# GpSimd block products: where the first pairwise decay product of each quad is issued, plus semaphore setup tidy-up

A Trainium2 kernel in raw Bass, reviewed for correctness before it was run.

## The reference

~~~python
import numpy as np
import jax
import jax.numpy as jnp
def _softmax(x, axis=-1):
    return jax.nn.softmax(x, axis=axis)
def _gelu(x):
    return jax.nn.gelu(x, approximate=True)
def _silu(x):
    return jax.nn.silu(x)
def _sigmoid(x):
    return jax.nn.sigmoid(x)
def _layernorm(x, axis=-1, eps=1e-05):
    m = jnp.mean(x, axis=axis, keepdims=True)
    v = jnp.var(x, axis=axis, keepdims=True)
    return (x - m) / jnp.sqrt(v + eps)
def _scatter_add(tgt, idx, src, axis=0):
    return tgt.at[idx].add(src)
def _segment_sum(src, seg, n):
    return jax.ops.segment_sum(src, seg, n)
kernel_name = 'mk_seq_postln_d1_jaxref_r8_1320ba'
def setup_inputs(seed: int=0):
    np.random.seed(seed)
    _w = jnp.asarray
    def _L0_attn_setup():
        import jax, jax.numpy as jnp
        import numpy as np
        EPS_NORM = 1e-05
        EPS_L2 = 1e-06
        CHUNK = 128
        def _short_conv(x, w):
            K = w.shape[1]
            T = x.shape[1]
            xp = jnp.pad(x, ((0, 0), (K - 1, 0), (0, 0)))
            y = sum((xp[:, i:i + T, :] * w[:, i] for i in range(K)))
            return jax.nn.silu(y)
        def _l2norm(x):
            return x * jax.lax.rsqrt(jnp.sum(x * x, axis=-1, keepdims=True) + EPS_L2)
        def _kda_scan(q, k, v, gk, beta):
            B, T, H, Dk = q.shape
            Dv = v.shape[-1]
            NC = T // CHUNK
            def c4(x):
                return jnp.transpose(x.reshape(B, NC, CHUNK, H, x.shape[-1]), (1, 2, 0, 3, 4))
            qc, kc, vc, gc = (c4(q), c4(k), c4(v), c4(gk))
            bc = jnp.transpose(beta.reshape(B, NC, CHUNK, H), (1, 2, 0, 3))
            def step(S, inp):
                q_t, k_t, v_t, g_t, b_t = inp
                S = S * jnp.exp(g_t)[..., None]
                err = v_t - jnp.einsum('bhk,bhkv->bhv', k_t, S)
                S = S + b_t[..., None, None] * (k_t[..., None] * err[..., None, :])
                o_t = jnp.einsum('bhk,bhkv->bhv', q_t, S)
                return (S, o_t)
            @jax.checkpoint
            def chunk_fn(S, xs):
                return jax.lax.scan(step, S, xs)
            S0 = jnp.zeros((B, H, Dk, Dv), q.dtype)
            _, o = jax.lax.scan(chunk_fn, S0, (qc, kc, vc, gc, bc))
            return jnp.transpose(o.reshape(T, B, H, Dv), (1, 0, 2, 3))
        def _forward(hidden_states, q_w, k_w, v_w, q_conv_w, k_conv_w, v_conv_w, f_w1, f_w2, b_w, A_log, dt_bias, g_w1, g_w2, g_b2, o_norm_w, o_w):
            B, T, D = hidden_states.shape
            H = A_log.shape[0]
            Dv = o_norm_w.shape[0]
            Dk = q_w.shape[1] // H
            q = _short_conv(hidden_states @ q_w, q_conv_w).reshape(B, T, H, Dk)
            k = _short_conv(hidden_states @ k_w, k_conv_w).reshape(B, T, H, Dk)
            v = _short_conv(hidden_states @ v_w, v_conv_w).reshape(B, T, H, Dv)
            g = (hidden_states @ f_w1 @ f_w2).reshape(B, T, H, Dk)
            gk = -jnp.exp(A_log)[:, None] * jax.nn.softplus(g + dt_bias.reshape(H, Dk))
            beta = jax.nn.sigmoid(hidden_states @ b_w)
            q = _l2norm(q) * Dk ** (-0.5)
            k = _l2norm(k)
            o = _kda_scan(q, k, v, gk, beta)
            gate = (hidden_states @ g_w1 @ g_w2 + g_b2).reshape(B, T, H, Dv)
            o = o * jax.lax.rsqrt(jnp.mean(o * o, axis=-1, keepdims=True) + EPS_NORM) * o_norm_w
            o = o * jax.nn.sigmoid(gate)
            return o.reshape(B, T, H * Dv) @ o_w
        key = jax.random.key(seed)
        B, T, D = (2, 512, 256)
        H, Dk, Dv = (16, 128, 128)
        KD, VD = (H * Dk, H * Dv)
        Kc = 4
        ks = jax.random.split(key, 16)
        s = 0.02
        n = lambda kk, sh: jax.random.normal(kk, sh, jnp.float32) * s
        return dict(hidden_states=jax.random.normal(ks[0], (B, T, D), jnp.float32), q_w=n(ks[1], (D, KD)), k_w=n(ks[2], (D, KD)), v_w=n(ks[3], (D, VD)), q_conv_w=n(ks[4], (KD, Kc)), k_conv_w=n(ks[5], (KD, Kc)), v_conv_w=n(ks[6], (VD, Kc)), f_w1=n(ks[7], (D, Dv)), f_w2=n(ks[8], (Dv, KD)), b_w=n(ks[9], (D, H)), A_log=jnp.log(jax.random.uniform(ks[10], (H,), jnp.float32, 1.0, 16.0)), dt_bias=jnp.zeros((KD,), jnp.float32), g_w1=n(ks[11], (D, Dv)), g_w2=n(ks[12], (Dv, VD)), g_b2=jnp.zeros((VD,), jnp.float32), o_norm_w=jnp.ones((Dv,), jnp.float32), o_w=n(ks[13], (VD, D)))
    _L0_attn_in = _L0_attn_setup()
    def _L0_ffn_setup():
        import jax, jax.numpy as jnp
        import numpy as np
        TOPK = 2
        NORM_TOPK = True
        SCALE = 1.0
        EPS = 1e-09
        key = jax.random.key(seed)
        ks = jax.random.split(key, 9)
        h, i, E = (256, 128, 16)
        std = 0.02
        return {'x': jax.random.normal(ks[0], (1, 256, h), jnp.float32), 'Wr': jax.random.normal(ks[1], (E, h), jnp.float32) * std, 'bias': jnp.zeros((E,), jnp.float32), 'Wg': jax.random.normal(ks[2], (E, h, i), jnp.float32) * std, 'Wu': jax.random.normal(ks[3], (E, h, i), jnp.float32) * std, 'Wd': jax.random.normal(ks[4], (E, i, h), jnp.float32) * std, 'sWg': jax.random.normal(ks[5], (h, i), jnp.float32) * std, 'sWu': jax.random.normal(ks[6], (h, i), jnp.float32) * std, 'sWd': jax.random.normal(ks[7], (i, h), jnp.float32) * std}
    _L0_ffn_in = _L0_ffn_setup()
    _d = {'L0_attn_hidden_states': _L0_attn_in['hidden_states'], 'L0_attn_q_w': _L0_attn_in['q_w'], 'L0_attn_k_w': _L0_attn_in['k_w'], 'L0_attn_v_w': _L0_attn_in['v_w'], 'L0_attn_q_conv_w': _L0_attn_in['q_conv_w'], 'L0_attn_k_conv_w': _L0_attn_in['k_conv_w'], 'L0_attn_v_conv_w': _L0_attn_in['v_conv_w'], 'L0_attn_f_w1': _L0_attn_in['f_w1'], 'L0_attn_f_w2': _L0_attn_in['f_w2'], 'L0_attn_b_w': _L0_attn_in['b_w'], 'L0_attn_A_log': _L0_attn_in['A_log'], 'L0_attn_dt_bias': _L0_attn_in['dt_bias'], 'L0_attn_g_w1': _L0_attn_in['g_w1'], 'L0_attn_g_w2': _L0_attn_in['g_w2'], 'L0_attn_g_b2': _L0_attn_in['g_b2'], 'L0_attn_o_norm_w': _L0_attn_in['o_norm_w'], 'L0_attn_o_w': _L0_attn_in['o_w'], 'L0_ffn_Wr': _L0_ffn_in['Wr'], 'L0_ffn_bias': _L0_ffn_in['bias'], 'L0_ffn_Wg': _L0_ffn_in['Wg'], 'L0_ffn_Wu': _L0_ffn_in['Wu'], 'L0_ffn_Wd': _L0_ffn_in['Wd'], 'L0_ffn_sWg': _L0_ffn_in['sWg'], 'L0_ffn_sWu': _L0_ffn_in['sWu'], 'L0_ffn_sWd': _L0_ffn_in['sWd']}
    _x0 = _d['L0_attn_hidden_states']
    _d['L0_attn_hidden_states'] = jax.random.normal(jax.random.fold_in(jax.random.key(seed), 1), (4, 1024, 256), dtype=_x0.dtype)
    del _x0
    return _d
def reference(L0_attn_hidden_states, L0_attn_q_w, L0_attn_k_w, L0_attn_v_w, L0_attn_q_conv_w, L0_attn_k_conv_w, L0_attn_v_conv_w, L0_attn_f_w1, L0_attn_f_w2, L0_attn_b_w, L0_attn_A_log, L0_attn_dt_bias, L0_attn_g_w1, L0_attn_g_w2, L0_attn_g_b2, L0_attn_o_norm_w, L0_attn_o_w, L0_ffn_Wr, L0_ffn_bias, L0_ffn_Wg, L0_ffn_Wu, L0_ffn_Wd, L0_ffn_sWg, L0_ffn_sWu, L0_ffn_sWd):
    def _L0_attn_ref(hidden_states, q_w, k_w, v_w, q_conv_w, k_conv_w, v_conv_w, f_w1, f_w2, b_w, A_log, dt_bias, g_w1, g_w2, g_b2, o_norm_w, o_w):
        import jax, jax.numpy as jnp
        import numpy as np
        EPS_NORM = 1e-05
        EPS_L2 = 1e-06
        CHUNK = 128
        def _short_conv(x, w):
            K = w.shape[1]
            T = x.shape[1]
            xp = jnp.pad(x, ((0, 0), (K - 1, 0), (0, 0)))
            y = sum((xp[:, i:i + T, :] * w[:, i] for i in range(K)))
            return jax.nn.silu(y)
        def _l2norm(x):
            return x * jax.lax.rsqrt(jnp.sum(x * x, axis=-1, keepdims=True) + EPS_L2)
        def _kda_scan(q, k, v, gk, beta):
            B, T, H, Dk = q.shape
            Dv = v.shape[-1]
            NC = T // CHUNK
            def c4(x):
                return jnp.transpose(x.reshape(B, NC, CHUNK, H, x.shape[-1]), (1, 2, 0, 3, 4))
            qc, kc, vc, gc = (c4(q), c4(k), c4(v), c4(gk))
            bc = jnp.transpose(beta.reshape(B, NC, CHUNK, H), (1, 2, 0, 3))
            def step(S, inp):
                q_t, k_t, v_t, g_t, b_t = inp
                S = S * jnp.exp(g_t)[..., None]
                err = v_t - jnp.einsum('bhk,bhkv->bhv', k_t, S)
                S = S + b_t[..., None, None] * (k_t[..., None] * err[..., None, :])
                o_t = jnp.einsum('bhk,bhkv->bhv', q_t, S)
                return (S, o_t)
            @jax.checkpoint
            def chunk_fn(S, xs):
                return jax.lax.scan(step, S, xs)
            S0 = jnp.zeros((B, H, Dk, Dv), q.dtype)
            _, o = jax.lax.scan(chunk_fn, S0, (qc, kc, vc, gc, bc))
            return jnp.transpose(o.reshape(T, B, H, Dv), (1, 0, 2, 3))
        def _forward(hidden_states, q_w, k_w, v_w, q_conv_w, k_conv_w, v_conv_w, f_w1, f_w2, b_w, A_log, dt_bias, g_w1, g_w2, g_b2, o_norm_w, o_w):
            B, T, D = hidden_states.shape
            H = A_log.shape[0]
            Dv = o_norm_w.shape[0]
            Dk = q_w.shape[1] // H
            q = _short_conv(hidden_states @ q_w, q_conv_w).reshape(B, T, H, Dk)
            k = _short_conv(hidden_states @ k_w, k_conv_w).reshape(B, T, H, Dk)
            v = _short_conv(hidden_states @ v_w, v_conv_w).reshape(B, T, H, Dv)
            g = (hidden_states @ f_w1 @ f_w2).reshape(B, T, H, Dk)
            gk = -jnp.exp(A_log)[:, None] * jax.nn.softplus(g + dt_bias.reshape(H, Dk))
            beta = jax.nn.sigmoid(hidden_states @ b_w)
            q = _l2norm(q) * Dk ** (-0.5)
            k = _l2norm(k)
            o = _kda_scan(q, k, v, gk, beta)
            gate = (hidden_states @ g_w1 @ g_w2 + g_b2).reshape(B, T, H, Dv)
            o = o * jax.lax.rsqrt(jnp.mean(o * o, axis=-1, keepdims=True) + EPS_NORM) * o_norm_w
            o = o * jax.nn.sigmoid(gate)
            return o.reshape(B, T, H * Dv) @ o_w
        return _forward(hidden_states, q_w, k_w, v_w, q_conv_w, k_conv_w, v_conv_w, f_w1, f_w2, b_w, A_log, dt_bias, g_w1, g_w2, g_b2, o_norm_w, o_w)
    def _L0_ffn_ref(x, Wr, bias, Wg, Wu, Wd, sWg, sWu, sWd):
        import jax, jax.numpy as jnp
        import numpy as np
        TOPK = 2
        NORM_TOPK = True
        SCALE = 1.0
        EPS = 1e-09
        b, s, h = x.shape
        E = Wr.shape[0]
        xt = x.reshape(b * s, h)
        logits = xt @ Wr.T + bias
        probs = jax.nn.softmax(logits, axis=-1)
        topk_val, topk_idx = jax.lax.top_k(probs, TOPK)
        if NORM_TOPK:
            w = topk_val / (jnp.sum(topk_val, axis=-1, keepdims=True) + EPS)
        else:
            w = topk_val
        w = w * SCALE
        g = jnp.einsum('th,ehi->tei', xt, Wg)
        u = jnp.einsum('th,ehi->tei', xt, Wu)
        y = jnp.einsum('tei,eih->teh', jax.nn.silu(g) * u, Wd)
        oh = jax.nn.one_hot(topk_idx, E, dtype=x.dtype)
        routed = jnp.einsum('tke,tk,teh->th', oh, w, y)
        shared = jax.nn.silu(xt @ sWg) * (xt @ sWu) @ sWd
        return (routed + shared).reshape(b, s, h)
    x = L0_attn_hidden_states
    x = _layernorm(x + _L0_attn_ref(x, L0_attn_q_w, L0_attn_k_w, L0_attn_v_w, L0_attn_q_conv_w, L0_attn_k_conv_w, L0_attn_v_conv_w, L0_attn_f_w1, L0_attn_f_w2, L0_attn_b_w, L0_attn_A_log, L0_attn_dt_bias, L0_attn_g_w1, L0_attn_g_w2, L0_attn_g_b2, L0_attn_o_norm_w, L0_attn_o_w), axis=-1)
    x = _layernorm(x + _L0_ffn_ref(x, L0_ffn_Wr, L0_ffn_bias, L0_ffn_Wg, L0_ffn_Wu, L0_ffn_Wd, L0_ffn_sWg, L0_ffn_sWu, L0_ffn_sWd), axis=-1)
    return x
_drawn_inputs = setup_inputs
def setup_inputs(seed=0):
    import zlib
    import numpy as np
    out = dict(_drawn_inputs(seed))
    spreads = {'L0_attn_dt_bias': (0.0, 0.8),
     'L0_attn_g_b2': (0.0, 0.8),
     'L0_attn_o_norm_w': (1.0, 0.6),
     'L0_ffn_bias': (0.0, 0.8)}
    factors = {'L0_attn_q_w': 8.0,
     'L0_attn_k_w': 8.0,
     'L0_attn_v_w': 8.0,
     'L0_attn_q_conv_w': 8.0,
     'L0_attn_k_conv_w': 8.0,
     'L0_attn_v_conv_w': 8.0,
     'L0_attn_f_w1': 8.0,
     'L0_attn_f_w2': 8.0,
     'L0_attn_b_w': 8.0,
     'L0_attn_A_log': 8.0,
     'L0_attn_g_w1': 8.0,
     'L0_attn_g_w2': 8.0,
     'L0_attn_o_w': 8.0,
     'L0_ffn_Wr': 7.266,
     'L0_ffn_Wg': 6.737,
     'L0_ffn_Wu': 6.673,
     'L0_ffn_Wd': 6.668,
     'L0_ffn_sWg': 4.856,
     'L0_ffn_sWu': 4.753,
     'L0_ffn_sWd': 4.774}
    for name, (base, spread) in spreads.items():
        noise = np.random.default_rng([zlib.crc32(name.encode()), seed]).standard_normal(out[name].shape)
        drawn = base * np.exp(spread * noise) if base else spread * noise
        out[name] = jnp.asarray(drawn.astype(out[name].dtype))
    for name, factor in factors.items():
        out[name] = (out[name] * factor).astype(out[name].dtype)
    return out
~~~

## The kernel before

This version passed the check below.

Parts that the change does not touch are left out, as marked.

~~~python
from contextlib import ExitStack
import numpy as np
import concourse.bass as bass
from concourse import mybir
FP = mybir.dt.float32
U32 = mybir.dt.uint32
ALU = mybir.AluOpType
ACT = mybir.ActivationFunctionType
B, T, D = 4, 1024, 256
H, DK = 16, 128
P = 128
KT = D // P
NCH = T // P
TAPS = 4
HALO = TAPS - 1
W = P + HALO
LEVELS = 7
HALF = P // 2
PRIMED = 1
E = 16
I = 128
EPS_NORM, EPS_L2, EPS_TOPK, EPS_LN = 1e-5, 1e-6, 1e-9, 1e-5
def build(nc, a, out):
    ctx = ExitStack()
    with ctx:
        def sb(name, shape, dt=FP):
            return ctx.enter_context(nc.sbuf_tensor(name, shape, dt))
        def ps(name):
            return ctx.enter_context(nc.psum_tensor(name, [P, 512], FP))
        def sem(name):
            return ctx.enter_context(nc.semaphore(name))
        def sems(name, n):
            return [sem(f"{name}{k}") for k in range(n)]
        XT = KT * (NCH + 1) * B * W
        XF = NCH * B * P
        arena = sb("arena", [P, XT + 2 * XF])
        xT = arena[:, 0:XT].rearrange("p (k c b w) -> p k c b w", k=KT, c=NCH + 1, b=B)
        xf = arena[:, XT:XT + XF].rearrange("p (c n) -> p c n", c=NCH)
        xg = arena[:, XT + XF:XT + 2 * XF].rearrange("p (c n) -> p c n", c=NCH)
        wgu = arena[:, 0:KT * (E + 1) * 2 * I].rearrange("p (k e n) -> p k e n", k=KT, e=E + 1)
        wdn = arena[:, KT * (E + 1) * 2 * I:(KT * 2 * I + D) * (E + 1)].rearrange("p (e n) -> p e n", e=E + 1)
        acc = sb("acc", [P, NCH, B, D])
        ow = sb("ow", [P, H, D])
        wqkv = sb("wqkv", [P, 3, KT, DK])
        wf2 = sb("wf2", [P, DK])
        wg2 = sb("wg2", [P, DK])
        convw = sb("convw", [P, 3, H + 1, TAPS])
        dtb = sb("dtb", [P, H + 1])
        gb2h = sb("gb2h", [P, H + 1])
        negA = sb("negA", [P, H + 1])
        beta = sb("beta", [P, H + 1, NCH, B])
        onw = sb("onw", [P, 1])
        ident = sb("ident", [P, P])
        ones = sb("ones", [P, 1])
        keep = sb("keep", [P, NCH])
        mhalf = sb("mhalf", [P, 16])
        mask = sb("mask", [P, LEVELS, HALF])
        qkd = sb("qkd", [P, 4, B, P])
        pre = sb("pre", [P, 2, B, P])
        sq = sb("sq", [P, 2, B, P])
        fsp = sb("fsp", [P, 4, B, P])
        FQ = sb("FQ", [P, 2, B, P])
        KR = sb("KR", [P, B, P])
        PB = sb("PB", [P, B * (P - 1)])
        NT = sb("NT", [P, LEVELS, B, P])
        XL = sb("XL", [P, LEVELS, B, P])
        TM = sb("TM", [P, B, P])
        TT = sb("TT", [P, B, P])
        AT = sb("AT", [P, B, P])
        R = sb("R", [P, B, P])
        U = sb("U", [P, B, P])
        KRt = sb("KRt", [P, B, P])
        S = sb("S", [P, B, P])
        gt = sb("gt", [P, B, P])
        G = sb("G", [P, B, P])
        onesrow, alog = KRt[0:1, 0], KRt[0:1, 1, 0:H]
        nxt = sb("nxt", [P, 4, B])
        cur = sb("cur", [P, 4, B])
        qk = sb("qk", [P, B])
        ssum = sb("ssum", [P, 2, B])
        sinv = sb("sinv", [P, 2, B])
        rr = sb("rr", [P, 3, B])
        flatN = NT[:].rearrange("p l b n -> p (l b n)")
        flatZ = XL[:].rearrange("p l b n -> p (l b n)")
        xn = flatN[:, 0:1024].rearrange("p (b n) -> p b n", b=B)
        x1 = flatN[:, 1024:2048].rearrange("p (b n) -> p b n", b=B)
        x1T = flatN[:, 2048:3072].rearrange("p (k n) -> p k n", k=KT)
        yo = flatZ[:, 0:1024].rearrange("p (b n) -> p b n", b=B)
        yn = flatZ[:, 1024:2048].rearrange("p (b n) -> p b n", b=B)
        sg = [flatZ[:, 2048 + 512 * s:2560 + 512 * s].rearrange("p (b n) -> p b n", b=B) for s in range(2)]
        hT = [qkd[:, s] for s in range(2)]
        scrap = sb("scrap", [P, 1])
        stats = sb("stats", [P, B, 6])
        mv = sb("mv", [P, B, 2])
        rstd = sb("rstd", [P, B])
        wrn = G[0:E, 0:2].rearrange("p a n -> p (a n)")
        wrT = sb("wrT", [P, KT, E])
        rbias = sb("rbias", [P, E])
        logit = AT[:, 0, 0:B * E].rearrange("p (b e) -> p b e", b=B)
        nmax = sb("nmax", [P, B])
        den = sb("den", [P, 2, B])
        top, topi, topf = (AT[:, 2, 8 * B * x:8 * B * (x + 1)].rearrange("p (b n) -> p b n", b=B) for x in range(3))
        topi = topi.bitcast(U32)
        tsum = sb("tsum", [P, B])
        tw = sb("tw", [P, B, 2])
        iot = sb("iot", [P, E])
        wsel = AT[:, 1, 0:2 * B * E].rearrange("p (x b e) -> p x b e", x=2, b=B)
        wexp = sb("wexp", [P, E + 1, B])
        pj = ctx.enter_context(nc.psum_tensor("pj", [P, 2, 2, 512], FP))
        b4, b5, b6, b7 = ps("b4"), ps("b5"), ps("b6"), ps("b7")
        def quad(bank):
            return bank[:, 0:512].rearrange("p (b n) -> p b n", b=B)
        pair = [pj[:, n].rearrange("p a (x w) -> p (a x) w", x=2) for n in range(2)]
        xnat = pre[:].rearrange("p a b n -> p (a b n)").rearrange("p (b n) -> p b n", b=B)
        xs = fsp[:, 0:2].rearrange("p a b n -> p (a b n)")
        gu = [[quad(pj[:, n, x]) for x in range(2)] for n in range(2)]
        dn = [[bank[:].rearrange("p (b n) -> p b n", b=2) for bank in two] for two in ((b4, b5), (b6, b7))]
        x1t = pj[:, 1].rearrange("p k n -> p (k n)").rearrange("p (k n) -> p k n", k=KT)
        lgt = pj[:, 1, 0, 0:B * E].rearrange("p (b e) -> p b e", b=B)
        bank_f, bank_g = pj[:, 1, 0], pj[:, 1, 1]
        sums_qk = bank_f[:, 0:3 * B].rearrange("p (x b) -> p x b", x=3)
        sums_o = bank_f[:, 3 * B:4 * B]
        def halves(ap, n):
            v = ap.rearrange("p b (m two n) -> p b m two n", two=2, n=n)
            return v[:, :, :, 0, :], v[:, :, :, 1, :]
        def part(bank, lo, n):
            return bank[:, lo:lo + B * HALF].rearrange("p (b m n) -> p b m n", b=B, n=n)
        s_const = sem("s_const")
        s_chain = {k: sem(f"s_chain_{k}") for k in ("pool", "dve", "act")}
        s_ld = sem("s_ld")
        s_xin, s_xtr, s_xcp, s_xtc, s_xfm, s_xfc = (sem(n) for n in ("s_xin", "s_xtr", "s_xcp", "s_xtc", "s_xfm", "s_xfc"))
        s_bm, s_bc, s_apm = sem("s_bm"), sem("s_bc"), sem("s_apm")
        w_loaded = sems("w_loaded", 5)
        proj_done = sems("proj_done", 5)
        tap_done = sems("tap_done", 3)
        conv_step = sems("conv_step", 3)
        conv_done = sems("conv_done", 3)
        silu_done = sems("silu_done", 3)
        sq_done = sems("sq_done", 2)
        qk_prod = sem("qk_prod")
        sums_done, sums_read, inv_done, nxt1, nxt_done, cur_done = (
            sem(n) for n in ("sums_done", "sums_read", "inv_done", "nxt1", "nxt_done", "cur_done"))
        cur_beta = sem("cur_beta")
        f_abs, f_relu, f_exp, f_ln, f_w1, f_sub, f_add, f_sum, d_exp, d_done, gate_done = (
            sem(n) for n in ("f_abs", "f_relu", "f_exp", "f_ln", "f_w1", "f_sub", "f_add", "f_sum", "d_exp", "d_done", "gate_done"))
        init_done, tm_init, tt_init, vt_done, at_init, vp_done = (
            sem(n) for n in ("init_done", "tm_init", "tt_init", "vt_done", "at_init", "vp_done"))
        x_mm, x_done, t_mm, t_add, kr_init = (sem(n) for n in ("x_mm", "x_done", "t_mm", "t_add", "kr_init"))
        lvl_mm = sem("lvl_mm")
        blk_done = sem("blk_done")
        lvl_upd = sem("lvl_upd")
        kk_done = sem("kk_done")
        qk_done = sem("qk_done")
        tt_mm = sem("tt_mm")
        tt_copied = sem("tt_copied")
        krt_mm, krt_done, y_mm, r_done, u_mm, u_done, o_mm, s_mm, s_done = (
            sem(n) for n in ("krt_mm", "krt_done", "y_mm", "r_done", "u_mm", "u_done", "o_mm", "s_mm", "s_done"))
        g_done, o2_done, osum_mm, ms_done, ms_eps, ms_pow, r_ready, out_mm, acc_done = (
            sem(n) for n in ("g_done", "o2_done", "osum_mm", "ms_done", "ms_eps", "ms_pow", "r_ready", "out_mm", "acc_done"))
        m_w = sem("m_w")
        (m_x, m_y, m_st, m_ag, m_ep, m_rs, m_x1, m_tr, m_xT, m_lg, m_lb, m_mx, m_nm, m_ex, m_rc, m_pr, m_tp, m_ti, m_tf,
         m_ts, m_te, m_tr2, m_tw, m_s0, m_s1, m_we, m_st2, m_ag2, m_ep2, m_rs2, m_yn, m_out) = (
            sem(n) for n in ("m_x m_y m_st m_ag m_ep m_rs m_x1 m_tr m_xT m_lg m_lb m_mx m_nm m_ex m_rc m_pr m_tp m_ti m_tf "
                             "m_ts m_te m_tr2 m_tw m_s0 m_s1 m_we m_st2 m_ag2 m_ep2 m_rs2 m_yn m_out").split())
        gu_mm, silu_e, h_e, dn_mm, sum_e = (sem(n) for n in ("gu_mm", "silu_e", "h_e", "dn_mm", "sum_e"))
        def wait(eng, s, value):
            if isinstance(value, int) and value <= 0:
                return
            eng.wait_ge(s, value)
        def upto(l, i, levels=LEVELS):
            return i * levels + (l + 1)
        def over_quads(eng, stage_a, body):
            stage_a(0, 0, 0)
            with eng.Fori(0, H) as h:
                with eng.Fori(0, NCH - 1) as c:
                    body(h * NCH + c, h, c, h, c + 1)
                body(h * NCH + (NCH - 1), h, NCH - 1, h + 1, 0)
        def bcast(ap, shape):
            return ap.to_broadcast(shape)
        block = ctx.enter_context(nc.Block())
        names = ("q", "k", "v")
        @block.sync
        def _(sp):
            for s in (o_mm, r_ready, acc_done, s_done, o2_done, osum_mm, ms_done, s_bm, s_xcp, s_xfc, s_bc, m_out,
                      h_e, dn_mm, sum_e):
                sp.sem_inc(s, PRIMED)
            n = 0
            for dst, src in (
                (convw[:, 0, 0:H], a["q_conv_w"].rearrange("(h p) t -> p h t", p=P)),
                (convw[:, 1, 0:H], a["k_conv_w"].rearrange("(h p) t -> p h t", p=P)),
                (convw[:, 2, 0:H], a["v_conv_w"].rearrange("(h p) t -> p h t", p=P)),
                (dtb[:, 0:H], a["dt_bias"].rearrange("(h p) -> p h", p=P)),
                (gb2h[:, 0:H], a["g_b2"].rearrange("(h p) -> p h", p=P)),
                (alog, a["A_log"].rearrange("(o h) -> o h", o=1)),
                (onw[:], a["o_norm_w"].rearrange("(p o) -> p o", o=1)),
                (ow[:], a["o_w"].rearrange("(h p) n -> p h n", p=P)),
                (wrn, a["Wr"]),
                (R[:, 0:2], a["f_w1"].rearrange("(k p) n -> p k n", p=P)),
                (R[:, 2:4], a["g_w1"].rearrange("(k p) n -> p k n", p=P)),
                (U[:, 0, 0:KT * H].rearrange("p (k h) -> p k h", k=KT), a["b_w"].rearrange("(k p) n -> p k n", p=P)),
                (rbias[:], a["bias"].partition_broadcast(P)),
            ):
                sp.dma_start(dst, src, allow_slow_non_contiguous=True).then_inc(s_ld, 16)
                n += 1
            def weights(h, prev):
                for x, name in enumerate(("q_w", "k_w", "v_w")):
                    wait(sp, proj_done[x], prev)
                    sp.dma_start(wqkv[:, x], a[name].rearrange("(k p) (h n) -> p k h n", p=P, n=DK)[:, :, h, :]
                                 ).then_inc(w_loaded[x], 16)
                for x, (dst, name) in enumerate(((wf2, "f_w2"), (wg2, "g_w2"))):
                    wait(sp, proj_done[3 + x], prev)
                    sp.dma_start(dst[:], a[name].rearrange("p (h n) -> p h n", n=DK)[:, h, :]).then_inc(w_loaded[3 + x], 16)
            xsrc = a["x"].rearrange("b (c p) d -> p c b d", p=P)
            sp.dma_start(xnat, xsrc[:, 0]).then_inc(s_xin, 16)
            weights(0, 0)
            with sp.Fori(1, NCH) as c:
                sp.wait_ge(s_xtr, c)
                sp.dma_start(xnat, xsrc[:, c]).then_inc(s_xin, 16)
            with sp.Fori(1, H) as h:
                weights(h, h * NCH)
            weights(0, H * NCH)
            sp.wait_ge(proj_done[4], H * NCH + 1)
            for k in range(KT):
                for x, (name, shared) in enumerate((("Wg", "sWg"), ("Wu", "sWu"))):
                    sp.dma_start(wgu[:, k, 0:E, x * I:(x + 1) * I],
                                 a[name].rearrange("e (k p) n -> p k e n", p=P)[:, k]).then_inc(m_w, 16)
                    sp.dma_start(wgu[:, k, E, x * I:(x + 1) * I],
                                 a[shared].rearrange("(k p) n -> p k n", p=P)[:, k]).then_inc(m_w, 16)
            sp.dma_start(wdn[:, 0:E], a["Wd"].rearrange("e p n -> p e n")).then_inc(m_w, 16)
            sp.dma_start(wdn[:, E], a["sWd"]).then_inc(m_w, 16)
            sp.wait_ge(out_mm, H * NCH)
            odst = out.rearrange("b (c p) d -> p c b d", p=P)
            sp.dma_start(xn, xsrc[:, 0]).then_inc(m_x, 16)
            with sp.Fori(1, NCH) as g:
                sp.wait_ge(m_y, g)
                sp.dma_start(xn, xsrc[:, g]).then_inc(m_x, 16)
                sp.wait_ge(m_yn, B * g)
                sp.dma_start(odst[:, g - 1], yn).then_inc(m_out, 16)
            sp.wait_ge(m_yn, B * NCH)
            sp.dma_start(odst[:, NCH - 1], yn).then_inc(m_out, 16)
            sp.wait_ge(m_out, PRIMED + 16 * NCH)
        @block.gpsimd
        def _(pool):
            cnt = [0]
            def link(ins):
                cnt[0] += 1
                ins.then_inc(s_chain["pool"], 1)
                pool.wait_ge(s_chain["pool"], cnt[0])
            for t, v in ((ident[:], 0.0), (ones[:], 1.0), (onesrow, 1.0), (keep[:], 1.0), (mhalf[:], -0.5),
                         (mask[:], 1.0), (NT[:], 0.0), (XL[:], 0.0), (S[:], 0.0),
                         (xT[:, :, 0, :, 0:HALO], 0.0), (convw[:, :, H], 0.0), (dtb[:, H:H + 1], 0.0),
                         (gb2h[:, H:H + 1], 0.0), (negA[:, H:H + 1], 0.0), (beta[:, H], 0.0), (wexp[:, E], 1.0)):
                link(nc.gpsimd.memset(t, v))
            link(nc.gpsimd.memset(keep[:, 0:1], 0.0))
            link(nc.gpsimd.iota(topi[:, 0:2, :].rearrange("p b n -> p (b n)").bitcast(mybir.dt.int32), [[1, E]], base=0, channel_multiplier=0))
            link(nc.gpsimd.tensor_copy(iot[:], topi[:, 0:2, :].rearrange("p b n -> p (b n)").bitcast(mybir.dt.int32)))
            link(nc.gpsimd.affine_select(out=ident[:], in_=ident[:], compare_op=ALU.not_equal, fill=1.0, base=0,
                                         pattern=[[-1, P]], channel_multiplier=1))
            for l in range(LEVELS):
                n = 1 << l
                m = HALF // n
                v = mask[:, l].rearrange("p (m n) -> p m n", n=n)
                link(nc.gpsimd.affine_select(out=v, in_=v, compare_op=ALU.is_ge, fill=0.0, base=0,
                                             pattern=[[-2 * n, m], [0, n]], channel_multiplier=1))
                link(nc.gpsimd.affine_select(out=v, in_=v, compare_op=ALU.is_ge, fill=0.0, base=n - 1,
                                             pattern=[[2 * n, m], [0, n]], channel_multiplier=-1))
            nc.gpsimd.memset(acc[:], 0.0).then_inc(s_const, 1)
            def softplus_add(j):
                pool.wait_ge(f_relu, j + 1)
                pool.wait_ge(f_sub, j + 1)
                nc.gpsimd.tensor_tensor(fsp[:, 3], fsp[:, 3], fsp[:, 0], ALU.add).then_inc(f_add, 1)
            def softplus_sum(j):
                pool.wait_ge(f_add, j + 1)
                pool.wait_ge(f_ln, j + 1)
                nc.gpsimd.tensor_tensor(fsp[:, 3], fsp[:, 3], fsp[:, 2], ALU.add).then_inc(f_sum, 1)
            def stage_a_prod(j):
                pool.wait_ge(silu_done[1], j + 1)
                nc.gpsimd.tensor_tensor(fsp[:, 2], qkd[:, 0], qkd[:, 1], ALU.mult).then_inc(qk_prod, 1)
            def stage_a_cols(j, h, c):
                pool.wait_ge(sums_read, j + 1)
                nc.gpsimd.tensor_tensor(sinv[:], ssum[:], mhalf[:, 0:2 * B].rearrange("p (x b) -> p x b", x=2), ALU.pow
                                        ).then_inc(inv_done, 1)
                pool.wait_ge(inv_done, j + 1)
                wait(pool, cur_done, j)
                nc.gpsimd.tensor_tensor(nxt[:, 0], sinv[:, 1], beta[:, h, c, :], ALU.mult).then_inc(nxt1, 1)
                nc.gpsimd.tensor_tensor(nxt[:, 3], sinv[:, 0], sinv[:, 0], ALU.mult)
                nc.gpsimd.tensor_copy(nxt[:, 2], sinv[:, 0])
                pool.wait_ge(nxt1, j + 1)
                nc.gpsimd.tensor_tensor(nxt[:, 1], nxt[:, 0], sinv[:, 1], ALU.mult).then_inc(nxt_done, 1)
            def stage_a_keep(j, h, c):
                pool.wait_ge(d_exp, j + 1)
                nc.gpsimd.tensor_tensor(qkd[:, 3, :, 0], qkd[:, 3, :, 0], bcast(keep[:, bass.ds(c, 1)], [P, B]), ALU.mult
                                        ).then_inc(d_done, 1)
            def init(j):
                pool.wait_ge(silu_done[1], j + 1)
                pool.wait_ge(d_done, j + 1)
                pool.wait_ge(o_mm, PRIMED + j)
                nc.gpsimd.tensor_tensor(FQ[:, 0], qkd[:, 1], qkd[:, 3], ALU.mult)
                nc.gpsimd.tensor_tensor(FQ[:, 1], qkd[:, 0], qkd[:, 3], ALU.mult).then_inc(init_done, 1)
            def prologue(j, h, c):
                pool.wait_ge(s_bc, PRIMED + NCH)
                softplus_add(j)
                softplus_sum(j)
                stage_a_keep(j, h, c)
                stage_a_prod(j)
                stage_a_cols(j, h, c)
                init(j)
            off = [0]
            for l in range(LEVELS):
                off.append(off[-1] + B * (HALF >> l))
            def blocks(l):
                if l == 0:
                    return qkd[:, 3].rearrange("p b n -> p (b n)")
                return PB[:, off[l - 1]:off[l]]
            def body(i, h, c, hn, cn):
                for l in range(LEVELS):
                    n = 1 << l
                    pl = blocks(l).rearrange("p (m two) -> p m two", two=2)
                    if l:
                        pool.wait_ge(blk_done, upto(l - 1, i))
                    nc.gpsimd.tensor_tensor(blocks(l + 1), pl[:, :, 0], pl[:, :, 1], ALU.mult).then_inc(blk_done, 1)
                    pool.wait_ge(lvl_mm, upto(l, i))
                    if l == 0:
                        pool.wait_ge(init_done, i + 1)
                    else:
                        pool.wait_ge(lvl_upd, upto(l - 1, i))
                    kl, _ = halves(KR[:], n)
                    kl = kl.rearrange("p b m n -> p (b m) n")
                    nc.gpsimd.tensor_tensor(kl, kl, bcast(pl[:, :, 1:2], [P, B * HALF // n, n]), ALU.mult)
                    fr = FQ[:].rearrange("p x b (m two n) -> p x (b m) two n", two=2, n=n)[:, :, :, 1, :]
                    nc.gpsimd.tensor_tensor(fr, fr, bcast(pl[:, :, 0:1].unsqueeze(1), [P, 2, B * HALF // n, n]), ALU.mult
                                            ).then_inc(lvl_upd, 1)
                    if l == 2:
                        softplus_add(i + 1)
                    if l == 3:
                        softplus_sum(i + 1)
                    if l == 5:
                        stage_a_keep(i + 1, hn, cn)
                stage_a_prod(i + 1)
                stage_a_cols(i + 1, hn, cn)
                init(i + 1)
                pool.wait_ge(ms_eps, i + 1)
                nc.gpsimd.tensor_tensor(rr[:, 1], rr[:, 0], mhalf[:, 0:B], ALU.pow).then_inc(ms_pow, 1)
                pool.wait_ge(ms_pow, i + 1)
                nc.gpsimd.tensor_tensor(rr[:, 2], rr[:, 1], cur[:, 2], ALU.mult).then_inc(r_ready, 1)
            over_quads(pool, prologue, body)
            def inv_std(done, there, g):
                pool.wait_ge(there, g + 1)
                nc.gpsimd.tensor_tensor(rstd[:], rstd[:], mhalf[:, 0:B], ALU.pow).then_inc(done, 1)
            inv_std(m_rs, m_ep, 0)
            with pool.Fori(1, NCH) as g:
                inv_std(m_rs, m_ep, g)
                inv_std(m_rs2, m_ep2, g - 1)
            inv_std(m_rs2, m_ep2, NCH - 1)
        @block.scalar
        def _(act):
            act.wait_ge(s_ld, 16 * 13)
            act.wait_ge(s_const, 1)
            nc.scalar.mul(gb2h[:, 0:H], gb2h[:, 0:H], 0.5)
            act.wait_ge(s_apm, 1)
            nc.scalar.activation(negA[:, 0:H], b4[:, 0:H], ACT.Exp).then_inc(s_chain["act"], 1)
            act.wait_ge(s_chain["act"], 1)
            nc.scalar.mul(negA[:, 0:H], negA[:, 0:H], -1.0).then_inc(s_chain["act"], 1)
            nc.scalar.copy(wrT[:], b4[:, 64:64 + KT * E].rearrange("p (k e) -> p k e", k=KT)).then_inc(s_chain["act"], 1)
            nc.scalar.mul(ow[:], ow[:], onw[:]).then_inc(s_chain["act"], 1)
            act.wait_ge(s_chain["act"], 4)
            with act.Fori(0, NCH) as c:
                act.wait_ge(s_xtr, c + 1)
                act.wait_ge(s_bm, PRIMED + c)
                nc.scalar.copy(xs, pj[:, 0].rearrange("p a n -> p (a n)")).then_inc(s_xcp, 1)
                act.wait_ge(s_xfm, c + 1)
                nc.scalar.copy(xf[:, c], b5[:])
                nc.scalar.copy(xg[:, c], b6[:]).then_inc(s_xfc, 1)
                act.wait_ge(s_bm, PRIMED + c + 1)
                nc.scalar.activation(beta[:, 0:H, c, :].rearrange("p h b -> p b h"),
                                     b7[:, 0:B * H].rearrange("p (b h) -> p b h", b=B), ACT.Sigmoid).then_inc(s_bc, 1)
            def tap(x, j, h):
                act.wait_ge(proj_done[x], j + 1)
                if x == 2:
                    act.wait_ge(silu_done[0], j + 1)
                elif x == 0:
                    wait(act, silu_done[2], j)
                else:
                    wait(act, silu_done[1], j)
                nc.scalar.activation(pre[:, x % 2], pair[x % 2][:, :, 0:P], ACT.Copy, scale=convw[:, x, h, 0:1]
                                     ).then_inc(tap_done[x], 1)
            def silu(x, j):
                act.wait_ge(conv_done[x], j + 1)
                wait(act, init_done, j)
                wait(act, vt_done, j)
                wait(act, qk_prod, j)
                nc.scalar.activation(qkd[:, x], pre[:, x % 2], ACT.Silu).then_inc(silu_done[x], 1)
            def square(x, j):
                act.wait_ge(silu_done[x], j + 1)
                wait(act, sums_done, j)
                if x == 0:
                    wait(act, osum_mm, PRIMED + j - 1)
                nc.scalar.activation(sq[:, x], qkd[:, x], ACT.Square).then_inc(sq_done[x], 1)
            def f_start(j, h):
                act.wait_ge(proj_done[3], j + 1)
                wait(act, f_sum, j)
                f = quad(bank_f)
                nc.scalar.activation(fsp[:, 1], f, ACT.Abs, bias=dtb[:, bass.ds(h, 1)]).then_inc(f_abs, 1)
                nc.scalar.activation(fsp[:, 0], f, ACT.Relu, bias=dtb[:, bass.ds(h, 1)]).then_inc(f_relu, 1)
            def f_e(j):
                act.wait_ge(f_abs, j + 1)
                nc.scalar.activation(fsp[:, 1], fsp[:, 1], ACT.Exp, scale=-1.0).then_inc(f_exp, 1)
            def f_l(j):
                act.wait_ge(f_exp, j + 1)
                wait(act, sums_done, j)
                nc.scalar.activation(fsp[:, 2], fsp[:, 1], ACT.Ln, bias=1.0).then_inc(f_ln, 1)
            def f_d(j, h):
                act.wait_ge(f_sum, j + 1)
                wait(act, lvl_upd, upto(0, j - 1))
                wait(act, blk_done, upto(0, j - 1))
                nc.scalar.activation(qkd[:, 3], fsp[:, 3], ACT.Exp, scale=negA[:, bass.ds(h, 1)]).then_inc(d_exp, 1)
            def gate(j, h):
                act.wait_ge(proj_done[4], j + 1)
                wait(act, g_done, j)
                nc.scalar.activation(gt[:], quad(bank_g), ACT.Tanh, bias=gb2h[:, bass.ds(h, 1)], scale=0.5).then_inc(gate_done, 1)
            def prologue(j, h, c):
                f_start(j, h)
                f_e(j)
                f_l(j)
                tap(0, j, h)
                f_d(j, h)
                tap(1, j, h)
                silu(0, j)
                square(0, j)
                tap(2, j, h)
                silu(1, j)
# ... lines 432 to 477 left out
        def _(dve):
# ... lines 479 to 517 left out
            def init_k(j):
                dve.wait_ge(silu_done[1], j + 1)
                wait(dve, krt_mm, j)
                nc.vector.tensor_copy(KR[:], qkd[:, 1]).then_inc(kr_init, 1)
                nc.vector.tensor_copy(TM[:], bcast(ident[:].unsqueeze(1), [P, B, P])).then_inc(tm_init, 1)
            def init_t(j):
# ... lines 524 to 536 left out
            def body(i, h, c, hn, cn):
                j = i + 1
                def level(l):
                    n = 1 << l
                    pp = quad(b4).rearrange("p b (x m n) -> p b x m n", x=2, n=n)
                    mk = bcast(mask[:, l].rearrange("p (m n) -> p m n", n=n).unsqueeze(1), [P, B, HALF // n, n])
                    dve.wait_ge(lvl_mm, upto(l, i))
                    if l == 0:
                        dve.wait_ge(at_init, i + 1)
                    else:
                        dve.wait_ge(qk_done, upto(l - 1, i))
                    _, right = halves(NT[:, l], n)
                    nc.vector.tensor_tensor(right, pp[:, :, 0], mk, ALU.mult).then_inc(kk_done, 1)
                    _, right = halves(AT[:], n)
                    nc.vector.copy_predicated(right, mk.bitcast(U32), pp[:, :, 1]).then_inc(qk_done, 1)
                def x_scale(l):
                    n = 1 << l
                    dve.wait_ge(x_mm, upto(l, i))
                    left, _ = halves(XL[:, l], n)
                    x = halves(quad(b5), n)[0] if l == 0 else part(b5, 0, n)
                    nc.vector.tensor_tensor(left, x,
                                            bcast(cur[:, 1].unsqueeze(2).unsqueeze(3), [P, B, HALF // n, n]),
                                            ALU.mult).then_inc(x_done, 1)
                def add_t(l):
                    n = 1 << l
                    left, _ = halves(TM[:], n)
                    if l == 0:
                        dve.wait_ge(tm_init, i + 1)
                        dve.wait_ge(x_done, upto(0, i))
                        new, _ = halves(XL[:, 0], n)
                    else:
                        dve.wait_ge(t_mm, i * (LEVELS - 2) + l)
                        dve.wait_ge(t_add, upto(l - 1, i, LEVELS - 1))
                        new = part(b6, 0, n)
                    nc.vector.tensor_tensor(left, left, new, ALU.add).then_inc(t_add, 1)
                def copy_tt(l):
                    n = 1 << l
                    dve.wait_ge(tt_mm, upto(l, i))
                    if l == 0:
                        dve.wait_ge(tt_init, i + 1)
                    else:
                        dve.wait_ge(tt_copied, upto(l - 1, i))
                    _, right = halves(TT[:], n)
                    if l < LEVELS - 1:
                        _, new = halves(quad(b7), n)
                        nc.vector.tensor_copy(right, new).then_inc(tt_copied, 1)
# ... lines 583 to 632 left out
                dve.wait_ge(s_mm, i + 1)
                dve.wait_ge(lvl_upd, upto(6, i))
                dve.wait_ge(blk_done, upto(6, i))
                p128 = PB[:, B * (P - 2):B * (P - 1)]
                for b in range(B):
                    ins = nc.vector.scalar_tensor_tensor(S[:, b], S[:, b], p128[:, b:b + 1], quad(b4)[:, b], ALU.mult, ALU.add)
# ... lines 639 to 775 left out
        def _(pe):
            def mm(o, l, r, start=True, stop=True, **kw):
                return nc.tensor.matmul(o, l, r, start=start, stop=stop, **kw)
            pe.wait_ge(s_ld, 16 * 13)
            pe.wait_ge(s_const, 1)
# ... lines 781 to 805 left out
            pe.wait_ge(s_bc, PRIMED + NCH)
            pe.wait_ge(s_chain["act"], 4)
            def proj(x, j, h, c, pairs=(0, 1)):
                if 0 in pairs:
# ... lines 810 to 815 left out
                    elif x == 2:
                        pe.wait_ge(conv_done[0], j + 1)
                for two in pairs:
                    for k in range(KT):
                        ins = mm(pair[x % 2][:, 2 * two:2 * two + 2, 0:W], wqkv[:, x, k], xT[:, k, c, 2 * two:2 * two + 2, :],
                                 start=(k == 0), stop=(k == KT - 1))
                if 1 in pairs:
# ... lines 823 to 839 left out
            def v_turned(j):
                pe.wait_ge(silu_done[2], j + 1)
                for b in range(B):
                    ins = nc.tensor.transpose(quad(b7)[:, b], qkd[:, 2, b], ident[:])
                ins.then_inc(vt_done, 1)
            def prologue(j, h, c):
# ... lines 846 to 853 left out
            def body(i, h, c, hn, cn):
                j = i + 1
                def level(l):
# ... lines 857 to 861 left out
                    else:
                        pe.wait_ge(lvl_upd, upto(l - 1, i))
                        pe.wait_ge(qk_done, upto(l - 1, i))
                    right = FQ[:].rearrange("p x b (m two n) -> p x b m two n", two=2, n=n)[:, :, :, :, 1, :]
                    for b in range(B):
                        ins = mm(quad(b4)[:, b], KR[:, b], right[:, :, b])
                    ins.then_inc(lvl_mm, 1)
                def x_(l):
                    n = 1 << l
                    pe.wait_ge(kk_done, upto(l, i))
                    if l == 0:
                        pe.wait_ge(acc_done, PRIMED + 2 * i)
                        for b in range(B):
                            ins = nc.tensor.transpose(quad(b5)[:, b], NT[:, 0, b], ident[:])
                    else:
                        pe.wait_ge(t_add, upto(l - 1, i, LEVELS - 1))
                        left, _ = halves(TM[:], n)
                        for b in range(B):
                            ins = mm(part(b5, 0, n)[:, b], NT[:, l, b], left[:, b])
                    ins.then_inc(x_mm, 1)
                def t_(l):
                    n = 1 << l
                    pe.wait_ge(x_done, upto(l, i))
                    pe.wait_ge(tt_copied, upto(l - 1, i))
                    left, _ = halves(XL[:, l], n)
                    for b in range(B):
                        ins = mm(part(b6, 0, n)[:, b], TT[:, b], left[:, b])
                    ins.then_inc(t_mm, 1)
                def tt_(l):
                    if l == 0:
                        pe.wait_ge(vp_done, i + 1)
                    else:
                        pe.wait_ge(tt_copied, upto(l - 1, i))
                    if l < LEVELS - 1:
                        pe.wait_ge(t_add, upto(l, i, LEVELS - 1))
                        for b in range(B):
                            ins = nc.tensor.transpose(quad(b7)[:, b], TM[:, b], ident[:])
                    else:
                        pe.wait_ge(x_done, upto(l, i))
                        _, right = halves(TT[:], 1 << l)
                        for b in range(B):
# ... lines 903 to 933 left out
                proj(2, j, hn, cn, (1,))
                pe.wait_ge(lvl_upd, upto(6, i))
                pe.wait_ge(qk_done, upto(6, i))
                for b in range(B):
                    ins = nc.tensor.transpose(quad(b4)[:, b], KR[:, b], ident[:])
# ... lines 939 to 949 left out
                sums(2, j)
                pe.wait_ge(tt_copied, upto(6, i))
                pe.wait_ge(r_done, i + 1)
                for b in range(B):
# ... lines 954 to 1019 left out
NAMES = {"x": "L0_attn_hidden_states"}
# ... lines 1021 to 1024 left out
def kernel(**inputs):
# ... lines 1026 to 1029 left out
    for short, name in NAMES.items():
        v = np.ascontiguousarray(inputs[name])
        arrays[f"in_{name}"] = v
        aps[short] = nc.dram_tensor(f"in_{name}", v.shape, mybir.dt.from_np(v.dtype), kind="ExternalInput").ap()
    out = nc.dram_tensor("out", (B, T, D), FP, kind="ExternalOutput").ap()
    build(nc, aps, out)
    r = run_bass_kernel_spmd(nc, [arrays], core_ids=[0])
    return r.results[0]["out"]
~~~

## The change

The first pairwise product of the decay blocks depends only on `qkd[:, 3]`, which is complete as soon as the quad's `init` may run. The change issues that product at the end of `init(j)`, one trip early, so level 0 of the next quad starts directly on its KR and FQ scaling. Levels 1 to 6 keep their products in the level loop through a shared helper `pair_blocks(l, i)`. The unused DVE entry of `s_chain` is dropped.

~~~diff
--- before.py
+++ after.py
@@ -125,9 +125,9 @@
             return v[:, :, :, 0, :], v[:, :, :, 1, :]
         def part(bank, lo, n):
             return bank[:, lo:lo + B * HALF].rearrange("p (b m n) -> p b m n", b=B, n=n)
         s_const = sem("s_const")
-        s_chain = {k: sem(f"s_chain_{k}") for k in ("pool", "dve", "act")}
+        s_chain = {k: sem(f"s_chain_{k}") for k in ("pool", "act")}
         s_ld = sem("s_ld")
         s_xin, s_xtr, s_xcp, s_xtc, s_xfm, s_xfc = (sem(n) for n in ("s_xin", "s_xtr", "s_xcp", "s_xtc", "s_xfm", "s_xfc"))
         s_bm, s_bc, s_apm = sem("s_bm"), sem("s_bc"), sem("s_apm")
         w_loaded = sems("w_loaded", 5)
@@ -264,8 +264,15 @@
                                              pattern=[[-2 * n, m], [0, n]], channel_multiplier=1))
                 link(nc.gpsimd.affine_select(out=v, in_=v, compare_op=ALU.is_ge, fill=0.0, base=n - 1,
                                              pattern=[[2 * n, m], [0, n]], channel_multiplier=-1))
             nc.gpsimd.memset(acc[:], 0.0).then_inc(s_const, 1)
+            off = [0]
+            for l in range(LEVELS):
+                off.append(off[-1] + B * (HALF >> l))
+            def blocks(l):
+                if l == 0:
+                    return qkd[:, 3].rearrange("p b n -> p (b n)")
+                return PB[:, off[l - 1]:off[l]]
             def softplus_add(j):
                 pool.wait_ge(f_relu, j + 1)
                 pool.wait_ge(f_sub, j + 1)
                 nc.gpsimd.tensor_tensor(fsp[:, 3], fsp[:, 3], fsp[:, 0], ALU.add).then_inc(f_add, 1)
@@ -290,36 +297,34 @@
             def stage_a_keep(j, h, c):
                 pool.wait_ge(d_exp, j + 1)
                 nc.gpsimd.tensor_tensor(qkd[:, 3, :, 0], qkd[:, 3, :, 0], bcast(keep[:, bass.ds(c, 1)], [P, B]), ALU.mult
                                         ).then_inc(d_done, 1)
+            def pair_blocks(l, i):
+                if l:
+                    pool.wait_ge(blk_done, upto(l - 1, i))
+                pl = blocks(l).rearrange("p (m two) -> p m two", two=2)
+                nc.gpsimd.tensor_tensor(blocks(l + 1), pl[:, :, 0], pl[:, :, 1], ALU.mult).then_inc(blk_done, 1)
             def init(j):
                 pool.wait_ge(silu_done[1], j + 1)
                 pool.wait_ge(d_done, j + 1)
                 pool.wait_ge(o_mm, PRIMED + j)
                 nc.gpsimd.tensor_tensor(FQ[:, 0], qkd[:, 1], qkd[:, 3], ALU.mult)
                 nc.gpsimd.tensor_tensor(FQ[:, 1], qkd[:, 0], qkd[:, 3], ALU.mult).then_inc(init_done, 1)
+                pair_blocks(0, j)
             def prologue(j, h, c):
                 pool.wait_ge(s_bc, PRIMED + NCH)
                 softplus_add(j)
                 softplus_sum(j)
                 stage_a_keep(j, h, c)
                 stage_a_prod(j)
                 stage_a_cols(j, h, c)
                 init(j)
-            off = [0]
-            for l in range(LEVELS):
-                off.append(off[-1] + B * (HALF >> l))
-            def blocks(l):
-                if l == 0:
-                    return qkd[:, 3].rearrange("p b n -> p (b n)")
-                return PB[:, off[l - 1]:off[l]]
             def body(i, h, c, hn, cn):
                 for l in range(LEVELS):
                     n = 1 << l
                     pl = blocks(l).rearrange("p (m two) -> p m two", two=2)
                     if l:
-                        pool.wait_ge(blk_done, upto(l - 1, i))
-                    nc.gpsimd.tensor_tensor(blocks(l + 1), pl[:, :, 0], pl[:, :, 1], ALU.mult).then_inc(blk_done, 1)
+                        pair_blocks(l, i)
                     pool.wait_ge(lvl_mm, upto(l, i))
                     if l == 0:
                         pool.wait_ge(init_done, i + 1)
                     else:
~~~

## The check

The check is the build for the chip, then a run in the instruction-level simulator with its race detector on. The run must end, and the outputs must be finite and agree with the reference within bounds. The ways it can end:

A. it passes
B. a data race: two accesses to the same memory (SBUF, PSUM or DRAM) that nothing orders, a PSUM bank conflict among them
C. a semaphore race: a wait that different increments can meet, or an increment or clear that is not ordered with a wait and can change what the wait sees
D. deadlock or hang: instructions wait on each other for ever, whether the build finds the cycle, the simulator stops, or the run times out
E. NaN or inf turns up in an output or on the way
F. wrong values: finite, but they differ from the reference by more than the check allows
G. a read of memory that was never written or still holds another tile's data, or an access out of bounds
H. the build refuses the kernel: no space, an operand or instruction that the hardware rules do not allow, or a check of the builder such as low-precision accumulation
I. the chip stops the program with an error

## The review, before the run

**RAW on `qkd[:, 3]`, the input of the moved product.** ACT writes it in `f_d(j)`, and GpSimd multiplies column 0 by `keep` in `stage_a_keep(j)`, which first waits for `d_exp`. In `init(j)`, `pool.wait_ge(d_done, j + 1)` stands before `pair_blocks(0, j)`, so both writes have landed. No visible code writes `qkd[:, 3]` between `init(j)` and level 0 of quad j, so the product has the same operands as before.

**WAR on `qkd[:, 3]`.** The next writer is `f_d(j + 1)`. It waits for `lvl_upd` at `upto(0, j)` and `blk_done` at `upto(0, j)`. The second is still exactly the completion of `pair_blocks(0, j)`. The first covers the KR and FQ scaling of level 0, which also read `blocks(0)`. Both guards hold.

**The output, `PB[:, 0:256]`, now written one trip early.**
- Its visible readers are `pair_blocks(1, i)` and the KR and FQ scaling of level 1, all on GpSimd in body i.
- The overwrite for quad i+1 comes in `init(i + 1)`, after all seven levels of body i.
- By then the queue has waited for `blk_done` at `upto(1, i)` and `lvl_upd` at `upto(1, i)`, both at level 2.
- DVE reads only `PB[:, B * (P - 2):B * (P - 1)]`, columns 504 to 508. This is `blocks(7)`, since `off[6]` is 256+128+64+32+16+8 = 504. The moved write does not touch it.
- The overwrite of `blocks(7)` sits at level 6 and is not moved.

**RAW on `blocks(1)`.** At level 1, `pair_blocks(1, i)` begins with `pool.wait_ge(blk_done, upto(0, i))`. The level 1 scaling follows it in the same queue, so it is covered too.

**Counts on `blk_done`.**
- The prologue gives 1 = `upto(0, 0)`.
- Body 0 adds six, for levels 1 to 6, giving 2 to 7; `upto(6, 0)` is 7.
- `init(1)` gives 8 = `upto(0, 1)`.
- In general body i spans 7i+2 to 7i+7, then 7i+8.
- Each wait value therefore still names the same product. One engine makes all increments, in order, so no wait can be met by a different producer.
- DVE's wait for 7i+7 may now find 7i+8 already there, which is harmless with a greater-or-equal wait.

**Deadlock.** `pair_blocks(0, j)` waits on nothing because of `if l:`. The waits of `init` are unchanged and in the same place. `ms_pow` and `r_ready` come one short instruction later. ACT's `f_d` wait on `blk_done` is met earlier than before. No new cycle appears.

**The padding quad, j = 128.** The last body now also multiplies pairs of the phantom quad's decays. `init(128)` already read that `qkd[:, 3]`, so it is written. With `negA[:, H]` zero it is exp(0) = 1, and column 0 is cleared by `keep`. The product is finite and is never read. `blk_done` ends at 897 with no waiter above 896. The expert phase reuses `qkd[:, 0]` and `qkd[:, 1]` as `hT`, neither of which the new instruction touches.

**Python scope.** `off` and `blocks` are defined before `pair_blocks` and `init`, and `body` still uses `blocks` for `pl`. The name `pair_blocks` does not shadow `pair`. Shapes are unchanged: 512 inputs give 256 outputs.

**Numerics and hardware rules.** The operations, operands and dtypes are the same. The moved instruction is SBUF only, as GpSimd requires.

**Least trusted place.** This is the removal of `"dve"` from `s_chain`. A remaining `s_chain["dve"]` in the unseen DVE lines would raise a KeyError during the build. Every visible use names `"pool"` or `"act"`, and visible DVE code uses dedicated semaphores. PE waits only for `s_chain["act"]`. A dead entry is the likely reading. A second, smaller doubt is an unseen waiter that used `blk_done` at level 0 as proof that body i had begun. The only visible level 0 waiter on another engine, `f_d`, also waits for `lvl_upd`.

Chances: A 92%, B 2%, C 1%, D 1%, E 0.5%, F 1%, G 0.5%, H 1.5%, I 0.5%.

Forecast: A.

## The result

The version passed the check.

## Which parts matter

Each of these was run through the same check:

- the change without its part at lines 129 to 129 (from `s_chain = {k: sem(f"s_chain_{k}") for k in ("pool", "dve", "act")}`) of the kernel before: passed the check
- the change without its part at lines 320 to 321 (from `pool.wait_ge(blk_done, upto(l - 1, i))`) of the kernel before: failed with a data race ("RaceCondition: Single-core race (core 0) / WRITE(PB) without proper synchronization with prior op WRITE(PB) which is Pool instruction #52, but this WRITE is only synchronized with Pool instructions through #46. / Prior Instruction I-268 :  PL TensorTensor out=[dt.float32@PB_set:[[508, 128], [1, 256]]] in=[dt.float32@qkd_set+1536:[[2048, 128], [2, 256]], dt.float32@qkd_set+1537:[[2048, 128], [2, 256]]] op=AluOpType.mult  update:S[blk_done]++1")

## Why

**Input of the moved product.** `pair_blocks(0, j)` reads `qkd[:, 3]`. ACT writes it in `f_d(j)`. GpSimd multiplies column 0 by `keep` in `stage_a_keep`, after waiting for `d_exp` and with an increment of `d_done`. `init(j)` waits `pool.wait_ge(d_done, j + 1)` before the product, so both writes have finished. No run puts the product ahead of that wait; the wait for `nxt1` in `stage_a_cols`, on a later GpSimd instruction, also stands between the column-0 write and the product.

**Next write of `qkd[:, 3]`.** `f_d(j + 1)` waits for `lvl_upd` and `blk_done`, both at `upto(0, j)`. The `blk_done` value is 7j+1, which is still the completion of level 0's product for quad j. Only the place of that increment moved, not its rank.

**Output, `PB[:, 0:256]`.** Quad i's product is in `init(i)` and the next overwrite is in `init(i + 1)`. Between them, `pair_blocks(1, i)` waits for `blk_done` at `upto(0, i)`. Level 2 then waits for `blk_done` and `lvl_upd` at `upto(1, i)`. The first write and all visible reads of these columns are therefore complete. The visible DVE code reads only columns 504 to 508.

**One product per level.** Once `init` issues the level 0 product, the body must skip it. The new body does so by putting the helper call under `if l:`. The run without the part at lines 320 to 321 shows what happens otherwise. That version keeps the unconditional product in the body, so level 0 is written twice, and the race detector reports a WRITE(PB) against a prior WRITE(PB).

The prior instruction matches `pair_blocks(0, j)`: 256 outputs, and inputs from `qkd_set+1536` with step 2, where 1536 is 3 · 512. The two instruction numbers in the report can also be placed:
- Counting back from #52 in the prologue, `FQ[:, 1]` is #51 and `FQ[:, 0]` is #50.
- `nxt[:, 1]` is #49, the copy into `nxt[:, 2]` is #48, and `nxt[:, 3]` is #47.
- `nxt[:, 0]` is #46, the instruction that increments `nxt1`.

The latest GpSimd instruction that GpSimd waits for before the duplicate is that one, through `pool.wait_ge(nxt1, j + 1)` (the later wait on `d_done` names an earlier instruction), and the report says "only synchronized with Pool instructions through #46". So the clash lies between the prologue's product and level 0 of the first body. Queue order on GpSimd did not count as ordering between the two writes.

**Counts.** The duplicate would also have added an eighth `blk_done` increment per quad, so `upto(1, 0)` = 2 could be met by it instead of level 1's product. The race came first, so this was not reached. In the passing version the prologue gives 1, body i gives 7i+2 to 7i+7, and `init(i + 1)` gives 7i+8. Every wait names the same product as before. The last quad's phantom product brings the total to 897, and the highest visible wait is 896.

**The dropped `"dve"` entry.** The full version builds, so nothing looks the key up during the build. The run that keeps the entry passes as well, so this part is neutral.

**Not settled.** No run removes the `blk_done` wait in `f_d`. Since `lvl_upd` at the same level comes from a later instruction in the same queue, that wait may be redundant. No timing is shown, so any gain from the earlier product is unknown.

## On a chip

The Trainium skill's GPSIMD Engine Reference says consecutive Pool instructions do not order one Q7 core against another. By the code, the moved product reads and writes the same partitions and its dependent uses stand behind semaphore waits, so that hazard does not arise here. Whether the whole kernel passes on a chip, and how fast, is shown by nothing above.

## The review in hindsight

The forecast was right. The deciding step was the list under "The output, `PB[:, 0:256]`", which found the two waits at level 2 that separate one quad's write from the next. With it went the `blk_done` count of 7i+2 to 7i+7, then 7i+8. The review did not lean on queue order for that overwrite, and the reduced run shows that queue order alone would not have been accepted.

The least trust went to the removed `"dve"` entry. The runs show that part to be harmless either way. With much of the DVE code left out it was a fair doubt, but the sensitive part of the change was elsewhere. Moving the product into `init` needs the body to stop issuing it at level 0, as the reduced run shows. The review stated the effect ("Body 0 adds six, for levels 1 to 6") without naming it as a condition on which the change rests. That is an omission of emphasis, not an error.

## What to carry to other kernels

When an instruction is hoisted out of a loop's first step into the setup of the next trip, check that the old site no longer issues it; a leftover copy here became a write-after-write race on the same buffer. Do not count GpSimd queue order as ordering: find the semaphore waits that put the new write after both the old write and its readers, the first trip after the prologue included. Then recount the semaphore and confirm that each wait value still names the same producer.
